# A change to a kernel

A Trainium2 kernel in raw Bass. Each change is traced through the code before it is run; then its result is given, and at the end why.

## The inputs

The reference program's inputs, by name, type and shape:

~~~text
x: float32 [8, 256, 256]
ctx_1024: float32 [8, 256, 256]
mask_BxS2_ff1: float32 [8, 256]
L0_xattn_W_Q: float32 [256, 256]
L0_xattn_b_Q: float32 [256]
L0_xattn_W_K: float32 [256, 256]
L0_xattn_b_K: float32 [256]
L0_xattn_W_V: float32 [256, 256]
L0_xattn_b_V: float32 [256]
L0_xattn_W_O: float32 [256, 256]
L0_xattn_b_O: float32 [256]
L0_ffn_gate_w: float32 [8, 256]
L0_ffn_expert_w: float32 [8, 256, 256]
L1_xattn_Wq: float32 [256, 256]
L1_xattn_bq: float32 [256]
L1_xattn_Wkv: float32 [256, 512]
L1_xattn_bkv: float32 [512]
L1_xattn_Wo: float32 [256, 256]
L1_xattn_bo: float32 [256]
L1_ffn_cn_w1: float32 [256, 256]
L1_ffn_cn_b1: float32 [256]
L1_ffn_cn_w2: float32 [256, 128]
L1_ffn_cn_b2: float32 [128]
L1_ffn_cn_w3: float32 [128, 64]
L1_ffn_cn_b3: float32 [64]
L1_ffn_cn_w4: float32 [64, 1]
L1_ffn_cn_b4: float32 [1]
L1_ffn_gc_w1: float32 [256, 128]
L1_ffn_gc_b1: float32 [128]
L1_ffn_gc_w2: float32 [128, 64]
L1_ffn_gc_b2: float32 [64]
L1_ffn_gc_w3: float32 [64, 1]
L1_ffn_gc_b3: float32 [1]
L1_ffn_adaptive_range: float32 [1]
L2_xattn_wq: float32 [256, 16]
L2_xattn_bq: float32 [16]
L2_xattn_wk: float32 [256, 16]
L2_xattn_bk: float32 [16]
L2_xattn_wv: float32 [256, 256]
L2_xattn_bv: float32 [256]
L2_xattn_wo: float32 [256, 256]
L2_xattn_bo: float32 [256]
L2_ffn_W_lin: float32 [256, 256]
L2_ffn_b_lin: float32 [256]
L2_ffn_gate_w: float32 [8, 256]
L2_ffn_left: float32 [8, 256, 4]
L2_ffn_right: float32 [8, 4, 256]
L3_xattn_Wq: float32 [256, 256]
L3_xattn_bq: float32 [256]
L3_xattn_Wk: float32 [256, 256]
L3_xattn_bk: float32 [256]
L3_xattn_Wv: float32 [256, 256]
L3_xattn_bv: float32 [256]
L3_ffn_w_gate: int32 [768, 256]
L3_ffn_w_up: int32 [768, 256]
L3_ffn_w_down: int32 [256, 768]
~~~

## The kernel

This version passes the check below. Parts that the changes do not touch are left out, as marked.

~~~python
import numpy as np
import concourse.bass as bass
from concourse import mybir
from contextlib import ExitStack
F32 = mybir.dt.float32
BF16 = mybir.dt.bfloat16
I32 = mybir.dt.int32
ALU = mybir.AluOpType
ACT = mybir.ActivationFunctionType
AX = mybir.AxisListType
P = 128
B, S, D = 8, 256, 256
LANES = 2
ITERS = B // LANES
T = S // P
KT = D // P
H, HD = 16, 16
GH = 4
ITEMS = LANES * H // GH
PARTS = 6
GROUPS = [(0, 3), (1, 2), (2, 1)]
KR = PARTS * HD
KM = KR + 2
E = 8
R = 4
HID = 768
HT = HID // P
LAYERS = 8
EPS = 1e-5
OFF = -1.0e30
def cantor_mask():
    idx = np.arange(S)
    d = np.abs(idx[:, None] - idx[None, :])
    x, ok = d.copy(), np.ones_like(d, dtype=bool)
    for _ in range(7):
        ok &= x % 3 != 1
        x //= 3
    ok &= x == 0
    return ok | (d <= 64)
PACK = [
# ... lines 41 to 56 left out
COLS, CUTS = {}, [0]
_at = 0
for _e in PACK:
    if _e == "cut":
        CUTS.append(_at)
    else:
        COLS[_e[0]] = (_at, _e[1], _e[2])
        _at += _e[2]
NCOLS = _at
CUTS.append(NCOLS)
IPACK = [("wg", KT * HID), ("wu", KT * HID), ("wd", HT * D)]
NI = sum(n for _, n in IPACK)
def program(nc, x_in, ctx_in, mask_in, pack, nomask, ipack, scratch, out):
    ctx = ExitStack()
    with ctx:
        def sb(name, shape, dt=F32):
            return ctx.enter_context(nc.sbuf_tensor(name, shape, dt))
        per = {}
        def sem(name, n=0):
            s = ctx.enter_context(nc.semaphore(name))
            per[s.name] = n
            return s
        def lane_sem(name, n):
            return [sem(f"{name}{b}", n) for b in range(LANES)]
        def nth(s, it, n):
            return it * per[s.name] + n
        w = sb("w", [P, NCOLS])
        wi = sb("wi", [P, NI])
        def W(name, *dims):
            at, p, n = COLS[name]
            v = w[0:p, at:at + n]
            return v.rearrange("p (a b) -> p a b", a=dims[0]) if dims else v
# ... lines 89 to 115 left out
        KA = [sb(f"KA{b}", [KM, H, S], BF16) for b in range(LANES)]
        QA = [sb(f"QA{b}", [KM, H, S], BF16) for b in range(LANES)]
# ... lines 118 to 122 left out
        PT = [sb(f"PT{i}", [P, GH, T, S]) for i in range(2)]
        OT = [sb(f"OT{i}", [P, S]) for i in range(2)]
# ... lines 125 to 149 left out
        AT = [sb(f"AT{b}", [P, KT, H]) for b in range(LANES)]
# ... lines 151 to 153 left out
        drep = [sb(f"drep{b}", [H, P]) for b in range(LANES)]
        sx = [sb(f"sx{b}", [P, KT, H]) for b in range(LANES)]
        mm = [sb(f"mm{b}", [H, D]) for b in range(LANES)]
        tw = [sb(f"tw{b}", [P, T, E * R]) for b in range(LANES)]
        twT = [h3T[b][0:E * R, :] for b in range(LANES)]
        v3 = resid
        rs = [sb(f"rs{b}", [P, T]) for b in range(LANES)]
        sg = attT
        hT = [PT[b][:, :, :, :].rearrange("p a b c -> p (a b) c") for b in range(LANES)]
        bank = [ctx.enter_context(nc.psum_tensor(f"bank{i}", [P, 512], F32)) for i in range(8)]
        dense = [[bank[4 * b + i] for i in range(4)] for b in range(LANES)]
        s_bank = [bank[i] for i in (0, 1, 7)]
        st_bank = [bank[i] for i in (2, 3, 5)]
        bank6b = bank[6][:, :].bitcast(BF16)
        w_in = [sem(f"w_in{n}") for n in range(len(CUTS) - 1)]
        wi_in = sem("wi_in")
        nomask_in = sem("nomask_in")
        small_ready = sem("small_ready")
        mask_ready = sem("mask_ready")
        ones_ready = sem("ones_ready")
        wi_ready = sem("wi_ready")
        x_in_s = lane_sem("x_in", 16)
        c_in_s = lane_sem("c_in", 16)
        m_in_s = lane_sem("m_in", 16)
        ctx_ps = lane_sem("ctx_ps", 1)
        ctx_t = lane_sem("ctx_t", 1)
        stats = lane_sem("stats", LAYERS)
        rstd_s = lane_sem("rstd_s", LAYERS)
        xh_s = lane_sem("xh_s", LAYERS)
        xhT_ps = lane_sem("xhT_ps", LAYERS)
        xhT_s = lane_sem("xhT_s", LAYERS)
        xb_s = lane_sem("xb_s", 5)
        x_new = lane_sem("x_new", LAYERS - 1)
        k_ps, v_ps, q_ps = (lane_sem(n, 2) for n in ("k_ps", "v_ps", "q_ps"))
        k_f, q_f, v_s = (lane_sem(n, 2) for n in ("k_f", "q_f", "v_s"))
        k_split, q_split = (lane_sem(n, 2) for n in ("k_split", "q_split"))
        k_out, q_out = (lane_sem(n, 2 * 16 * KT) for n in ("k_out", "q_out"))
        k_rows, q_rows = (lane_sem(n, 2 * 16 * len(GROUPS)) for n in ("k_rows", "q_rows"))
        attT_ps, attT_s, o_ps = (lane_sem(n, 2) for n in ("attT_ps", "attT_s", "o_ps"))
        NI2 = 2 * ITEMS
        s_ps = sem("s_ps", NI2 * GH)
        max_s = sem("max_s", NI2 * GH)
        mq_s = sem("mq_s", NI2)
        mT_ps = sem("mT_ps", NI2)
        negm_s = sem("negm_s", NI2)
        m_rows = [sem(f"m_rows{i}", NI2 * 16) for i in range(2)]
        st_ps = sem("st_ps", NI2 * GH)
        exp_s = sem("exp_s", NI2 * GH)
        pv_ps = sem("pv_ps", NI2)
        ot_s = sem("ot_s", NI2)
        otT_ps = sem("otT_ps", NI2)
        att_s = sem("att_s", NI2)
        gate_ps = lane_sem("gate_ps", 1)
        one_s = lane_sem("one_s", 1)
        ex_ps = lane_sem("ex_ps", T * 4)
        ex_used = lane_sem("ex_used", T * 4)
        oT_ps, oT_s = (lane_sem(n, 2) for n in ("oT_ps", "oT_s"))
        o_new = lane_sem("o_new", 3)
        n1_ps = lane_sem("n1_ps", 6)
        n1_s = lane_sem("n1_s", 6)
        n2_ps, n2_s, n3_ps, n3_s, n4_ps, n4_s = (lane_sem(n, 3) for n in ("n2_ps", "n2_s", "n3_ps", "n3_s", "n4_ps", "n4_s"))
        gc_ps, gc_s = (lane_sem(n, 4) for n in ("gc_ps", "gc_s"))
        third_pe, third_act, third_dve = lane_sem("third_pe", 7), lane_sem("third_act", 4), lane_sem("third_dve", 5)
        rank_pe, rank_act, rank_dve = lane_sem("rank_pe", 3), lane_sem("rank_act", 2), lane_sem("rank_dve", 2)
        last_pe, last_act, last_dve = lane_sem("last_pe", 6), lane_sem("last_act", 4), lane_sem("last_dve", 3)
        gu_ps, silu_s, hid_s = (lane_sem(n, HT) for n in ("gu_ps", "silu_s", "hid_s"))
        dn_ps = lane_sem("dn_ps", 1)
        stored = lane_sem("stored", 16)
        DVE_LINKS, ACT_LINKS, POOL_LINKS = 0, 0, 0
        dve_own = sem("dve_own")
        pool_own = sem("pool_own")
        block = ctx.enter_context(nc.Block())
        item = [(b, g) for b in range(LANES) for g in range(H // GH)]
        MHA = {0: dict(k="wk0", bk="bk0", v="wv0", bv="bv0", q="wq0", o="wo0", bo="bo0"),
               1: dict(k="wk1", bk="bk1", v="wv1", bv="bv1", q="wq1", o="wo1", bo="bo1")}
        LANE = range(LANES)
        @block.sync
        def _(sp):
            def load(n):
                sp.dma_start(w[:, CUTS[n]:CUTS[n + 1]], pack[:, CUTS[n]:CUTS[n + 1]]).then_inc(w_in[n], 16)
            for b in LANE:
                sp.dma_start(cin[b][:, :, :], ctx_in[b].rearrange("(t p) d -> p t d", p=P)).then_inc(c_in_s[b], 16)
            load(0)
            for b in LANE:
                sp.dma_start(xin[b][:, :, :], x_in[b].rearrange("(t p) d -> p t d", p=P)).then_inc(x_in_s[b], 16)
                sp.dma_start(mrow[b][:, :], mask_in[b:b + 1, :]).then_inc(m_in_s[b], 16)
            for i in range(2):
                sp.dma_start(OT[i][:, :], nomask[:, i * S:(i + 1) * S]).then_inc(nomask_in, 16)
            load(1)
            def write(parts, which, out_s, split_s, b, r, m):
                sp.wait_ge(split_s[b], nth(split_s[b], r, m + 1))
                for k in range(KT):
                    sp.dma_start(scratch[b, which, :, k * P:(k + 1) * P, :].rearrange("c p s -> p c s"),
                                 parts[b][:, k, :, :]).then_inc(out_s[b], 16)
            def read(dst, which, out_s, rows_s, b, r, m):
                sp.wait_ge(out_s[b], nth(out_s[b], r, 16 * KT * (m + 1)))
                at = 0
                for part, n in GROUPS:
                    src = scratch[b, which].rearrange("c (d h) s -> c d (h s)", h=H)
                    src = src[0:n] if which else src[part:part + 1].to_broadcast([n, HD, H * S])
                    sp.dma_start(dst[b][at * HD:(at + n) * HD, :, :].rearrange("p h s -> p (h s)"), src
                                 ).then_inc(rows_s[b], 16)
                    at += n
            def keys(r, m):
                for b in LANE:
                    write(kparts, 1, k_out, k_split, b, r, m)
                for b in LANE:
                    read(KA, 1, k_out, k_rows, b, r, m)
            def queries(b, r, m):
                write(qparts, 0, q_out, q_split, b, r, m)
                read(QA, 0, q_out, q_rows, b, r, m)
            keys(0, 0)
            for b in LANE:
                queries(b, 0, 0)
            load(2)
            sp.dma_start(wi[:, :].bitcast(I32), ipack).then_inc(wi_in, 16)
            for n in range(3, len(CUTS) - 1):
                load(n)
            with sp.Fori(0, ITERS) as it:
                for m in range(2):
                    if m:
                        keys(it, 1)
                        queries(0, it, 1)
                    for n, (b, g) in enumerate(item):
                        if m == 1 and n == 2:
                            queries(1, it, 1)
                        j = m * ITEMS + n
                        sp.wait_ge(negm_s, nth(negm_s, it, j + 1))
                        for c in range(2):
                            sp.dma_start(QA[b][KR + c:KR + c + 1, g * GH:(g + 1) * GH, :],
                                         negm[c * GH:(c + 1) * GH, j % 2, :]).then_inc(m_rows[j % 2], 16)
                    if m == 0:
                        for b in LANE:
                            nx = (it * LANES + LANES + b) % B
                            sp.wait_ge(third_pe[b], nth(third_pe[b], it, 2))
                            sp.dma_start(cin[b][:, :, :], ctx_in[bass.ds(nx, 1), :, :].rearrange("a (t p) d -> p (a t) d", p=P)
                                         ).then_inc(c_in_s[b], 16)
                            sp.wait_ge(xb_s[b], nth(xb_s[b], it, 1))
                            sp.dma_start(xin[b][:, :, :], x_in[bass.ds(nx, 1), :, :].rearrange("a (t p) d -> p (a t) d", p=P)
                                         ).then_inc(x_in_s[b], 16)
                keys(it + 1, 0)
                for b in LANE:
                    queries(b, it + 1, 0)
                for b in LANE:
                    sp.wait_ge(x_new[b], nth(x_new[b], it, LAYERS - 1))
                    sp.dma_start(out[bass.ds(it * LANES + b, 1), :, :].rearrange("a (t p) d -> p (a t) d", p=P),
                                 x[b][:, :, :]).then_inc(stored[b], 16)
                for b in LANE:
                    nx = (it * LANES + LANES + b) % B
                    sp.wait_ge(stored[b], nth(stored[b], it, 16))
                    sp.dma_start(mrow[b][:, :], mask_in[bass.ds(nx, 1), :]).then_inc(m_in_s[b], 16)
            for b in LANE:
                sp.wait_ge(stored[b], 16 * ITERS)
                sp.wait_ge(x_in_s[b], 16 * (ITERS + 1))
                sp.wait_ge(c_in_s[b], 16 * (ITERS + 1))
                sp.wait_ge(m_in_s[b], 16 * (ITERS + 1))
                sp.wait_ge(k_out[b], nth(k_out[b], ITERS, 16 * KT))
                sp.wait_ge(k_rows[b], nth(k_rows[b], ITERS, 16 * len(GROUPS)))
                sp.wait_ge(q_out[b], nth(q_out[b], ITERS, 16 * KT))
                sp.wait_ge(q_rows[b], nth(q_rows[b], ITERS, 16 * len(GROUPS)))
        @block.gpsimd
        def _(pool):
            chain = [0]
            per[pool_own.name] = POOL_N = 2 * LAYERS + 2 * 2
            def link(ins, it=None):
                chain[0] += 1
                ins.then_inc(pool_own, 1)
                pool.wait_ge(pool_own, chain[0] if it is None else base + it * POOL_N + chain[0])
            def norm(b, L, r, it):
                pool.wait_ge(stats[b], nth(stats[b], r, L + 1))
                link(pool.tensor_tensor(veps[b][:, :], mv[b][:, :, 1], epsm[:, :], ALU.add), it)
                pool.tensor_tensor(rstd[b][:, :], veps[b][:, :], powm[:, :], ALU.pow).then_inc(rstd_s[b], 1)
            def split_k(b, m, r, it):
                f, parts = k_of[m], kparts
                pool.wait_ge(k_f[b], nth(k_f[b], r, m + 1))
                pool.tensor_tensor(parts[b][:, :, 1, :], f[b][:, :, :], parts[b][:, :, 0, :], ALU.subtract)
                link(pool.tensor_tensor(f[b][:, :, :], f[b][:, :, :], parts[b][:, :, 0, :], ALU.subtract), it)
                pool.tensor_tensor(parts[b][:, :, 2, :], f[b][:, :, :], parts[b][:, :, 1, :],
                                   ALU.subtract).then_inc(k_split[b], 1)
            def prepare(r, it=None):
                for b in LANE:
                    norm(b, 0, r, it)
            link(pool.memset(powm[:, :], -0.5))
            link(pool.memset(epsm[:, :], EPS))
            prepare(0)
            for b in LANE:
                split_k(b, 0, 0, None)
            for b in LANE:
                link(pool.memset(vaug[b][:, :, :, HD:32], 0.0))
                pool.memset(vaug[b][:, :, :, HD:HD + 1], 1.0).then_inc(ones_ready, 1)
            base = chain[0]
            pool.wait_ge(w_in[2], 16)
            pool.wait_ge(wi_in, 16)
            pool.tensor_scalar(wi[:, :], wi[:, :].bitcast(I32), 1.0 / 127.0, None, ALU.mult).then_inc(wi_ready, 1)
            with pool.Fori(0, ITERS) as it:
                chain[0] = 0
                def plus(b, bias, src=x):
                    for t in range(T):
                        last = pool.tensor_tensor(xb[b][:, t, :], src[b][:, t, :], W(bias), ALU.add)
                    last.then_inc(xb_s[b], 1)
                for b in LANE:
                    pool.wait_ge(x_in_s[b], nth(x_in_s[b], it, 16))
                    plus(b, "bo0", xin)
                for b in LANE:
                    norm(b, 1, it, it)
                    pool.wait_ge(xh_s[b], nth(xh_s[b], it, 2))
                    pool.tensor_tensor(xb[b][:, :, :], x[b][:, :, :], xh[b][:, :, :], ALU.add).then_inc(xb_s[b], 1)
                pool.wait_ge(w_in[3], 16)
                norm(0, 2, it, it)
                for b in LANE:
                    split_k(b, 1, it, it)
                plus(0, "bo1")
                norm(1, 2, it, it)
                plus(1, "bo1")
                for b in LANE:
                    norm(b, 3, it, it)
                pool.wait_ge(w_in[4], 16)
                for L, bias in ((4, "bao"), (5, "blin"), (6, None), (7, None)):
                    for b in LANE:
                        norm(b, L, it, it)
                        if bias:
                            plus(b, bias)
                    if L == 6:
                        for b in LANE:
                            split_k(b, 0, it + 1, it)
                prepare(it + 1, it)
                assert chain[0] == POOL_N, chain[0]
        @block.scalar
        def _(act):
            act.wait_ge(w_in[0], 16)
            def keys(b, m, r, ps):
                act.wait_ge(k_ps[b], nth(k_ps[b], r, m + 1))
                for k in range(KT):
                    act.activation(kparts[b][:, k, 0, :], ps[:, k * S:(k + 1) * S], ACT.Identity,
                                   bias=W(MHA[m]["bk"])[:, k:k + 1])
                    last = act.activation(k_of[m][b][:, k, :], ps[:, k * S:(k + 1) * S], ACT.Identity,
                                          bias=W(MHA[m]["bk"])[:, k:k + 1])
                last.then_inc(k_f[b], 1)
            def context(b, r):
                act.wait_ge(ctx_ps[b], nth(ctx_ps[b], r, 1))
                act.copy(ctxT[b][:, :, :].rearrange("p k s -> p (k s)"), dense[b][2][:, :]).then_inc(ctx_t[b], 1)
            def turned(b, L, r):
                act.wait_ge(xhT_ps[b], nth(xhT_ps[b], r, L + 1))
                act.copy(xhT[b][:, :, :].rearrange("p k s -> p (k s)"), dense[b][0][:, :]).then_inc(xhT_s[b], 1)
            def queries(b, m, r):
                act.wait_ge(q_ps[b], nth(q_ps[b], r, m + 1))
                for k in range(KT):
                    last = act.activation(qf[b][:, k, :], dense[b][m][:, k * S:(k + 1) * S], ACT.Identity,
                                          bias=bqs[m][:, k:k + 1], scale=1.0 / HD ** 0.5)
                last.then_inc(q_f[b], 1)
            def third_exp(b, r):
                act.wait_ge(third_dve[b], nth(third_dve[b], r, 1))
                act.activation(kh[b][:, :, :], kz[b][:, :, :], ACT.Exp, scale=-1.0).then_inc(third_act[b], 1)
            def third_sums(b, r):
                act.wait_ge(third_pe[b], nth(third_pe[b], r, 2))
                act.copy(AT[b][:, :, :].rearrange("p k h -> p (k h)"), dense[b][3][:, 0:KT * H])
                act.copy(ks[b][:, :], dense[b][3][0:1, 64:64 + H]).then_inc(third_act[b], 1)
            def third_mm(b, r, ps):
                act.wait_ge(third_pe[b], nth(third_pe[b], r, 5))
                act.copy(mm[b][:, :], ps[0:H, 0:D]).then_inc(third_act[b], 1)
            for b in LANE:
                context(b, 0)
            for b in LANE:
                third_exp(b, 0)
            for b in LANE:
                keys(b, 0, 0, dense[b][2])
            for b in LANE:
# ... lines 421 to 429 left out
            with act.Fori(0, ITERS) as it:
                def evac_xhT(b, L):
                    turned(b, L, it)
                def evac_att(b, m):
                    act.wait_ge(attT_ps[b], nth(attT_ps[b], it, m + 1))
                    act.copy(attT[b][:, :, :].rearrange("p k s -> p (k s)"), dense[b][0][:, :]).then_inc(attT_s[b], 1)
                for m in range(2):
                    L = 2 * m
# ... lines 438 to 444 left out
                    for s in range(ITEMS + 5):
                        j = m * ITEMS + s
                        for h in range(GH):
                            if 0 <= s - 3 < ITEMS:
                                n = j - 3
                                act.wait_ge(st_ps, nth(st_ps, it, GH * n + h + 1))
                                if n >= 2 and h == 0:
                                    act.wait_ge(pv_ps, nth(pv_ps, it, n - 1))
                                act.activation(PT[n % 2][:, h, :, :].rearrange("p t s -> p (t s)"),
                                               st_bank[(GH * (s - 3) + h) % 3][:, :], ACT.Exp).then_inc(exp_s, 1)
                            if h == 1 and 0 <= s - 1 < ITEMS:
                                act.wait_ge(mT_ps, nth(mT_ps, it, j))
                                if j - 1 >= 2:
                                    act.wait_ge(m_rows[(j - 3) % 2], nth(m_rows[0], it, 32 * ((j - 3) // 2 + 1)))
                                act.copy(negm[:, (j - 1) % 2, :], bank6b[0:2 * GH, 512:512 + S]).then_inc(negm_s, 1)
                            if h == 1 and 0 <= s - 4 < ITEMS:
                                n = j - 4
                                act.wait_ge(pv_ps, nth(pv_ps, it, n + 1))
                                if n >= 2:
                                    act.wait_ge(otT_ps, nth(otT_ps, it, n - 1))
                                act.copy(OT[n % 2][:, :], bank[4][:, 0:S]).then_inc(ot_s, 1)
                        if m == 1 and s == 0:
                            evac_xhT(1, 2)
                        if m == 1 and s == 1:
                            queries(1, 1, it)
                        if s == 8:
# ... lines 471 to 476 left out
                def glob(b, n):
                    act.wait_ge(gc_ps[b], nth(gc_ps[b], it, n))
                    if n == 1:
                        ins = act.copy(gcT[b][:, :], dense[b][3][:, 0:KT])
                    elif n == 2:
                        ins = act.activation(g1[b][:, :], dense[b][3][:, 4:5], ACT.Gelu, bias=W("gb1"))
                    elif n == 3:
                        ins = act.activation(g2[b][:, :], dense[b][3][0:64, 8:9].to_broadcast([64, P]), ACT.Gelu, bias=W("gb2"))
                    else:
                        ins = act.activation(tg[b][:, :], dense[b][3][:, 12:13], ACT.Tanh, bias=hb3[:, :], scale=0.5)
                    ins.then_inc(gc_s[b], 1)
                def turn(b, c):
                    if c == 0 and b == 1:
                        evac_xhT(b, 3)
                    elif c:
                        act.wait_ge(oT_ps[b], nth(oT_ps[b], it, c))
                        act.copy(xhT[b][:, :, :].rearrange("p k s -> p (k s)"), dense[b][0][:, :]).then_inc(oT_s[b], 1)
# ... lines 494 to 510 left out
                def last_key(b):
                    act.wait_ge(last_pe[b], nth(last_pe[b], it, 1))
                    for k in range(KT):
                        last = act.activation(kf[b][:, k, :], dense[b][3][:, k * S:(k + 1) * S], ACT.Identity,
                                              bias=W("bk3")[:, k:k + 1])
                    last.then_inc(last_act[b], 1)
# ... lines 517 to 543 left out
                def turn_low_rank(b):
                    act.wait_ge(rank_pe[b], nth(rank_pe[b], it, 2))
                    act.copy(twT[b], dense[b][2][0:E * R, 0:S]).then_inc(rank_act[b], 1)
# ... lines 547 to 549 left out
                def last_query(b):
                    evac_xhT(b, 6)
                    act.wait_ge(last_pe[b], nth(last_pe[b], it, 3))
                    for k in range(KT):
                        last = act.activation(qf[b][:, k, :], dense[b][1][:, k * S:(k + 1) * S], ACT.Identity,
                                              bias=bqs[2][:, k:k + 1], scale=1.0 / HD ** 0.5)
                    last.then_inc(last_act[b], 1)
                def last_exp(b):
                    act.wait_ge(last_dve[b], nth(last_dve[b], it, 3))
                    for t in range(T):
                        last = act.activation(att[b][:, t, :], dense[b][0][:, t * S:(t + 1) * S], ACT.Exp,
                                              bias=m1[b][:, t:t + 1], accum_out=rs[b][:, t:t + 1])
                    last.then_inc(last_act[b], 1)
                def last_turn(b):
                    act.wait_ge(last_pe[b], nth(last_pe[b], it, 5))
                    act.copy(attT[b][:, :, :].rearrange("p k s -> p (k s)"), dense[b][1][:, :]).then_inc(last_act[b], 1)
                def next_keys(b):
                    act.wait_ge(q_out[b], nth(q_out[b], it, 2 * 16 * KT))
                    act.wait_ge(x_new[b], nth(x_new[b], it, 5))
                    keys(b, 0, it + 1, dense[b][2])
# ... lines 570 to 597 left out
        def _(dve):
            chain = [0]
            per[dve_own.name] = DVE_N = 140
            def link(ins, it=None, part=False):
                chain[0] += 1
                ins.then_inc(dve_own, 1)
                dve.wait_ge(dve_own, chain[0] if it is None else base + it * DVE_N + chain[0])
                if part:
                    dve.memset(junk[:, :], 0.0)
            def norm(b, L, it, src=x):
                for t in range(T):
                    last = dve.bn_stats(bst[b][:, t, :], src[b][:, t, :])
                link(last, it, part=True)
                for t in range(T):
                    last = dve.bn_aggr(mv[b][:, t, :], bst[b][:, t, :])
                last.then_inc(stats[b], 1)
            def norm2(b, L, r, src=x):
                dve.wait_ge(rstd_s[b], nth(rstd_s[b], r, L + 1))
                for t in range(T):
                    last = dve.tensor_scalar(xh[b][:, t, :], src[b][:, t, :], mv[b][:, t, 0:1], rstd[b][:, t:t + 1],
                                             ALU.subtract, ALU.mult)
                last.then_inc(xh_s[b], 1)
            def values(b, m, r):
                dve.wait_ge(v_ps[b], nth(v_ps[b], r, m + 1))
                ps = dense[b][2] if m == 0 else (dense[0][3], dense[1][1])[b]
                for t in range(T):
                    last = dve.tensor_tensor(
                        vaug[b][:, t, :, 0:HD], ps[:, t * D:(t + 1) * D].rearrange("p (h d) -> p h d", h=H),
                        W(MHA[m]["bv"]).rearrange("p (h d) -> p h d", h=H), ALU.add)
                last.then_inc(v_s[b], 1)
            def prepare(r, it=None):
                for b in LANE:
                    dve.wait_ge(x_in_s[b], nth(x_in_s[b], r, 16))
                    norm(b, 0, it, xin)
                for b in LANE:
                    norm2(b, 0, r, xin)
            def split_q(b, m, r, it):
                f, parts = qf, qparts
                dve.wait_ge(q_f[b], nth(q_f[b], r, m + 1))
                dve.wait_ge(k_out[b], nth(k_out[b], r, 16 * KT * (m + 1)))
                link(dve.tensor_copy(parts[b][:, :, 0, :], f[b][:, :, :]), it)
                link(dve.tensor_tensor(f[b][:, :, :], f[b][:, :, :], parts[b][:, :, 0, :], ALU.subtract), it)
                link(dve.tensor_copy(parts[b][:, :, 1, :], f[b][:, :, :]), it)
                dve.tensor_tensor(parts[b][:, :, 2, :], f[b][:, :, :], parts[b][:, :, 1, :], ALU.subtract).then_inc(q_split[b], 1)
            def third_z(b, r):
                dve.wait_ge(third_pe[b], nth(third_pe[b], r, 1))
                dve.tensor_tensor(kz[b][:, :, :].rearrange("p t h -> p (t h)"), dense[b][3][:, 0:T * H], W("bak"),
                                  ALU.add).then_inc(third_dve[b], 1)
            def third_sigmoid(b, r, it):
                dve.wait_ge(third_act[b], nth(third_act[b], r, 1))
                link(dve.tensor_scalar(kz[b][:, :, :], kh[b][:, :, :], 1.0, None, ALU.add), it)
                dve.reciprocal(kh[b][:, :, :], kz[b][:, :, :]).then_inc(third_dve[b], 1)
            def third_diagonal(b, r, it, ps):
                dve.wait_ge(third_pe[b], nth(third_pe[b], r, 3))
                link(dve.tensor_tensor(kvm[b], ps[0:H, 0:D], W("diag"), ALU.mult), it)
                link(dve.tensor_reduce(dg[b][:, :], kvm[b].rearrange("h (g d) -> h d g", d=HD), AX.X, ALU.add), it)
                dve.tensor_copy(drep[b][:, :].rearrange("h (g d) -> h g d", d=HD),
                                dg[b][:, :].unsqueeze(1).to_broadcast([H, P // HD, HD])).then_inc(third_dve[b], 1)
            def third_state(b, r, ps):
                dve.wait_ge(third_pe[b], nth(third_pe[b], r, 4))
                dve.tensor_tensor(sx[b][:, :, :], ps[:, 0:H].unsqueeze(1).to_broadcast([P, KT, H]),
                                  W("pick", KT), ALU.mult).then_inc(third_dve[b], 1)
# ... lines 660 to 691 left out
            with dve.Fori(0, ITERS) as it:
                chain[0] = 0
                def update(b, L, ps, out_s, n, early, k):
                    dve.wait_ge(out_s[b], nth(out_s[b], it, n))
                    if early:
                        dve.wait_ge(xb_s[b], nth(xb_s[b], it, k))
                    src = xb if early else x
                    ins = dve.tensor_tensor(x[b][:, :, :].rearrange("p t d -> p (t d)"), ps,
                                            src[b][:, :, :].rearrange("p t d -> p (t d)"), ALU.add)
                    ins.then_inc(x_new[b], 1)
                    dve.wait_ge(x_new[b], nth(x_new[b], it, max(L, 1)))
                def choose(b):
                    dve.wait_ge(gate_ps[b], nth(gate_ps[b], it, 1))
                    v = dense[b][1][:, 0:T * E].rearrange("p (t e) -> p t e", t=T)
                    link(dve.tensor_reduce(m1[b][:, :], v, AX.X, ALU.max), it)
                    for t in range(T):
                        last = dve.scalar_tensor_tensor(r1[b][:, t, :], v[:, t, :], m1[b][:, t:t + 1], W("desc"),
                                                        ALU.is_equal, ALU.mult)
                    link(last, it)
                    link(dve.tensor_reduce(m2[b][:, :], r1[b][:, :, :], AX.X, ALU.max), it)
                    for t in range(T):
                        last = dve.tensor_scalar(one[b][:, t, :], r1[b][:, t, :], m2[b][:, t:t + 1], None, ALU.is_equal)
                    last.then_inc(one_s[b], 1)
# ... lines 715 to 735 left out
                for m in range(2):
                    L = 2 * m
                    for s in range(ITEMS + 5):
                        j = m * ITEMS + s
                        for h in range(GH):
                            if s < ITEMS:
                                dve.wait_ge(s_ps, nth(s_ps, it, GH * j + h + 1))
                                dve.tensor_reduce(mx[:, j % 2, h, :], s_bank[(GH * s + h) % 3][:, :].rearrange("p (t s) -> p t s", t=T),
                                                  AX.X, ALU.max).then_inc(max_s, 1)
                            if h == 0 and 0 <= s - 5 < ITEMS:
                                n, (b, g) = j - 5, item[s - 5]
                                dve.wait_ge(otT_ps, nth(otT_ps, it, n + 1))
# ... lines 748 to 753 left out
                        if s < ITEMS:
# ... lines 755 to 759 left out
                            dve.scalar_tensor_tensor(mq[:, j % 2, :, 1, :], v, -1.0, mq[:, j % 2, :, 0, :],
                                                     ALU.mult, ALU.subtract).then_inc(mq_s, 1)
                        if m == 1 and s == 1:
                            split_q(1, 1, it, it)
                        if s == 10:
                            update(0, L, dense[0][1][:, :], o_ps, m + 1, True, 1 + 2 * m)
                            norm(0, L + 1, it)
                            norm2(0, L + 1, it)
                    update(1, L, dense[1][1][:, :], o_ps, m + 1, True, 1 + 2 * m)
                    norm(1, L + 1, it)
                    if m == 0:
# ... lines 771 to 810 left out
                def third_query(b):
                    dve.wait_ge(third_act[b], nth(third_act[b], it, 4))
                    dve.tensor_scalar(qh[b][:, :], qh[b][:, :], 0.5, 0.5, ALU.mult, ALU.add).then_inc(third_dve[b], 1)
                def last_value(b):
                    dve.wait_ge(last_pe[b], nth(last_pe[b], it, 2))
                    for t in range(T):
                        last = dve.tensor_tensor(v3[b][:, t, :], dense[b][3][:, t * D:(t + 1) * D], W("bv3"), ALU.add)
                    last.then_inc(last_dve[b], 1)
                def logits(b):
                    dve.wait_ge(rank_pe[b], nth(rank_pe[b], it, 1))
                    v = dense[b][1][:, 0:T * 40].rearrange("p (t e) -> p t e", t=T)
                    link(dve.tensor_copy(sc[b][:, :, :], v), it)
                    link(dve.tensor_reduce(m2[b][:, :], sc[b][:, :, 0:E], AX.X, ALU.max), it)
                    dve.tensor_scalar(m1[b][:, :], m2[b][:, :], -1.0, None, ALU.mult).then_inc(rank_dve[b], 1)
# ... lines 825 to 853 left out
                norm2(1, 4, it)
                update(0, 4, dense[0][0][:, :], third_pe, 7, True, 4)
                norm(0, 5, it)
                third_query(1)
                norm2(0, 5, it)
                dve.wait_ge(w_in[4], 16)
                last_value(0)
                update(1, 4, dense[1][0][:, :], third_pe, 7, True, 4)
                norm(1, 5, it)
                logits(0)
# ... lines 864 to 867 left out
                def low_rank(b):
                    dve.wait_ge(rank_pe[b], nth(rank_pe[b], it, 3))
                    dve.wait_ge(xb_s[b], nth(xb_s[b], it, 5))
                    for t in range(T):
                        last = dve.tensor_tensor(x[b][:, t, :], dense[b][3 - 3 * t][:, 0:D], xb[b][:, t, :], ALU.add)
                    last.then_inc(x_new[b], 1)
                    dve.wait_ge(x_new[b], nth(x_new[b], it, 5))
                    norm(b, 6, it)
                def last_max(b):
                    dve.wait_ge(last_pe[b], nth(last_pe[b], it, 4))
                    link(dve.tensor_reduce(m2[b][:, :], dense[b][0][:, :].rearrange("p (t s) -> p t s", t=T), AX.X, ALU.max), it)
                    dve.tensor_scalar(m1[b][:, :], m2[b][:, :], -1.0, None, ALU.mult).then_inc(last_dve[b], 1)
# ... lines 880 to 893 left out
                def last_update(b):
                    dve.wait_ge(last_act[b], nth(last_act[b], it, 3))
                    link(dve.reciprocal(m2[b][:, :], rs[b][:, :]), it)
                    dve.wait_ge(last_pe[b], nth(last_pe[b], it, 6))
                    for t in range(T):
                        last = dve.scalar_tensor_tensor(x[b][:, t, :], dense[b][3][:, t * D:(t + 1) * D], m2[b][:, t:t + 1],
                                                        x[b][:, t, :], ALU.mult, ALU.add)
                    last.then_inc(x_new[b], 1)
                    dve.wait_ge(x_new[b], nth(x_new[b], it, 6))
                    norm(b, 7, it)
# ... lines 904 to 924 left out
                for b in LANE:
                    update(b, 7, dense[b][3][:, :], dn_ps, 1, False, 0)
                assert chain[0] == DVE_N, chain[0]
        @block.tensor
        def _(pe):
            pe.wait_ge(w_in[0], 16)
            def project_T(ps, name, src, rows=KT):
                for k in range(rows):
                    for kk in range(KT):
                        last = pe.matmul(ps[:, k * S:(k + 1) * S], W(name, KT)[:, kk, k * P:(k + 1) * P],
                                         src[:, kk, :], start=(kk == 0), stop=(kk == KT - 1))
                return last
            def project(ps, name, src):
                for t in range(T):
                    for kk in range(KT):
                        last = pe.matmul(ps[:, t * D:(t + 1) * D], src[:, kk, t * P:(t + 1) * P],
                                         W(name, KT)[:, kk, :], start=(kk == 0), stop=(kk == KT - 1))
                return last
            def transpose_all(ps, src):
                for k in range(KT):
                    for t in range(T):
                        last = pe.transpose(ps[:, k * S + t * P:k * S + (t + 1) * P], src[:, t, k * P:(k + 1) * P], ident)
                return last
            def keep_warm(ps, n):
                for _ in range(n):
                    pe.matmul(ps[:, :], identb[:, :], maskb[:, :, :].rearrange("p t s -> p (t s)"), start=True, stop=True)
            def context(b, r):
                pe.wait_ge(c_in_s[b], nth(c_in_s[b], r, 16))
                transpose_all(dense[b][2], cin[b]).then_inc(ctx_ps[b], 1)
            def keys(b, r):
                pe.wait_ge(ctx_t[b], nth(ctx_t[b], r, 1))
                project_T(dense[b][2], "wk0", ctxT[b]).then_inc(k_ps[b], 1)
            def values(b, r):
                pe.wait_ge(k_f[b], nth(k_f[b], r, 1))
                project(dense[b][2], "wv0", ctxT[b]).then_inc(v_ps[b], 1)
            def turn_x(b, L, r):
                pe.wait_ge(xh_s[b], nth(xh_s[b], r, L + 1))
                transpose_all(dense[b][0], xh[b]).then_inc(xhT_ps[b], 1)
            def queries(b, m, r):
                pe.wait_ge(xhT_s[b], nth(xhT_s[b], r, 2 * m + 1))
                project_T(dense[b][m], MHA[m]["q"], xhT[b]).then_inc(q_ps[b], 1)
            def third_z(b, r):
                pe.wait_ge(ctx_t[b], nth(ctx_t[b], r, 1))
                for t in range(T):
                    for kk in range(KT):
                        last = pe.matmul(dense[b][3][:, t * H:(t + 1) * H], ctxT[b][:, kk, t * P:(t + 1) * P],
                                         W("ak", KT)[:, kk, :], start=(kk == 0), stop=(kk == KT - 1))
                last.then_inc(third_pe[b], 1)
            def third_sums(b, r):
                pe.wait_ge(third_dve[b], nth(third_dve[b], r, 2))
                for k in range(KT):
                    for t in range(T):
                        pe.matmul(dense[b][3][:, k * H:(k + 1) * H], cin[b][:, t, k * P:(k + 1) * P], kh[b][:, t, :],
                                  start=(t == 0), stop=(t == T - 1))
                for t in range(T):
                    last = pe.matmul(dense[b][3][0:1, 64:64 + H], W("ones")[:, 0:1], kh[b][:, t, :],
                                     start=(t == 0), stop=(t == T - 1))
                last.then_inc(third_pe[b], 1)
            def third_kv(b, r, ps):
                pe.wait_ge(third_act[b], nth(third_act[b], r, 2))
                for kk in range(KT):
                    pe.matmul(ps[0:H, 0:D], AT[b][:, kk, :], W("av", KT)[:, kk, :], start=(kk == 0), stop=False)
                pe.matmul(ps[0:H, 0:D], ks[b][:, :], W("bav"), start=False, stop=True).then_inc(third_pe[b], 1)
            def third_state(b, r, ps):
                pe.wait_ge(third_dve[b], nth(third_dve[b], r, 3))
                pe.matmul(ps[:, 0:H], drep[b][:, :], W("tri"), start=True, stop=True).then_inc(third_pe[b], 1)
            def third_mm(b, r, ps):
                pe.wait_ge(third_dve[b], nth(third_dve[b], r, 4))
                for kk in range(KT):
                    last = pe.matmul(ps[0:H, 0:D], sx[b][:, kk, :], W("ao", KT)[:, kk, :],
                                     start=(kk == 0), stop=(kk == KT - 1))
                last.then_inc(third_pe[b], 1)
# ... lines 997 to 1017 left out
            with pe.Fori(0, ITERS) as it:
                def norm(b, L):
                    turn_x(b, L, it)
                def turn_att(b, m):
                    pe.wait_ge(att_s, nth(att_s, it, m * ITEMS + (b + 1) * ITEMS // LANES))
                    transpose_all(dense[b][0], att[b]).then_inc(attT_ps[b], 1)
                def att_out(b, m):
                    pe.wait_ge(attT_s[b], nth(attT_s[b], it, m + 1))
                    project(dense[b][1], MHA[m]["o"], attT[b]).then_inc(o_ps[b], 1)
                def gate(b):
                    pe.wait_ge(xhT_s[b], nth(xhT_s[b], it, 2))
                    for t in range(T):
                        for kk in range(KT):
                            last = pe.matmul(dense[b][1][:, t * E:(t + 1) * E], xhT[b][:, kk, t * P:(t + 1) * P],
                                             W("gate0", KT)[:, kk, :], start=(kk == 0), stop=(kk == KT - 1))
                    last.then_inc(gate_ps[b], 1)
                def experts(b, n):
                    t, i = n // 4, n % 4
                    if n >= 2:
                        pe.wait_ge(ex_used[b], nth(ex_used[b], it, n - 1))
                    for kk in range(KT):
                        last = pe.matmul(dense[b][2 + i % 2][:, :], xhT[b][:, kk, t * P:(t + 1) * P],
                                         W("exp0", KT)[:, kk, i * 512:(i + 1) * 512],
                                         start=(kk == 0), stop=(kk == KT - 1))
                    last.then_inc(ex_ps[b], 1)
                def glob(b, n):
# ... lines 1044 to 1054 left out
                    elif n == 3:
                        last = pe.matmul(dense[b][3][0:64, 8:9], W("gw2"), g1[b][:, :], start=True, stop=True)
                    else:
                        last = pe.matmul(dense[b][3][:, 12:13], g2[b][:, :], W("gw3"), start=True, stop=True)
                    last.then_inc(gc_ps[b], 1)
                def net(b, c, layer):
# ... lines 1061 to 1078 left out
                    elif layer == 3:
                        pe.wait_ge(n2_s[b], nth(n2_s[b], it, c + 1))
                        pe.matmul(dense[b][1][0:64, 0:S], W("cw3"), h2T[b][:, :], start=True, stop=True).then_inc(n3_ps[b], 1)
                    else:
                        pe.wait_ge(n3_s[b], nth(n3_s[b], it, c + 1))
                        for t in range(T):
                            last = pe.matmul(dense[b][2][:, t:t + 1], h3T[b][:, t * P:(t + 1) * P], W("cw4"),
                                             start=True, stop=True)
                        last.then_inc(n4_ps[b], 1)
                pe.wait_ge(w_in[1], 16)
# ... lines 1089 to 1091 left out
                for m in range(2):
                    L = 2 * m
                    for s in range(ITEMS + 5):
                        j = m * ITEMS + s
                        for h in range(GH):
                            if s < ITEMS:
                                b, g = item[s]
                                hh = g * GH + h
                                if g == 0 and h == 0:
                                    pe.wait_ge(k_rows[b], nth(k_rows[b], it, 16 * len(GROUPS) * (m + 1)))
                                    pe.wait_ge(q_rows[b], nth(q_rows[b], it, 16 * len(GROUPS) * (m + 1)))
                                if s == 0 and h == 2:
                                    pe.wait_ge(third_act[1], nth(third_act[1], it, 3))
                                    if m == 0:
# ... lines 1106 to 1111 left out
                                for t in range(T):
                                    last = pe.matmul(ps[:, t * S:(t + 1) * S], QA[b][0:KR, hh, t * P:(t + 1) * P],
                                                     KA[b][0:KR, hh, :], start=True, stop=(m == 0))
                                    if m == 1:
                                        last = pe.matmul(ps[:, t * S:(t + 1) * S], identb[:, :], maskb[:, t, :],
                                                         start=False, stop=True)
                                last.then_inc(s_ps, 1)
                            if 0 <= s - 3 < ITEMS:
                                n, (b, g) = j - 3, item[s - 3]
                                hh = g * GH + h
                                if h == 0:
                                    pe.wait_ge(m_rows[n % 2], nth(m_rows[0], it, 32 * (n // 2 + 1)))
                                if n % ITEMS == 0 and h == 0:
                                    pe.wait_ge(v_s[0], nth(v_s[0], it, m + 1))
                                    pe.wait_ge(third_act[0], nth(third_act[0], it, 3))
# ... lines 1127 to 1129 left out
                                for t in range(T):
                                    last = pe.matmul(ps[:, t * S:(t + 1) * S], KA[b][0:KM, hh, t * P:(t + 1) * P],
                                                     QA[b][0:KM, hh, :], start=True, stop=(m == 0))
                                    if m == 1:
                                        last = pe.matmul(ps[:, t * S:(t + 1) * S], identb[:, :], maskb[:, t, :],
                                                         start=False, stop=True)
                                last.then_inc(st_ps, 1)
                            if h == 0 and 0 <= s - 4 < ITEMS:
                                n, (b, g) = j - 4, item[s - 4]
                                if g == 0:
# ... lines 1140 to 1148 left out
                                last.then_inc(pv_ps, 1)
                            if m == 1 and s == 1 and h == 1:
                                pe.wait_ge(v_s[1], nth(v_s[1], it, 2))
                                queries(1, 1, it)
                            if h == 1 and 0 <= s - 1 < ITEMS:
                                n = j - 1
                                pe.wait_ge(mq_s, nth(mq_s, it, n + 1))
# ... lines 1156 to 1163 left out
                        if 0 <= s - 4 < ITEMS:
# ... lines 1165 to 1171 left out
                            last.then_inc(otT_ps, 1)
                        if m == 1 and s == 1:
                            keep_warm(bank[4], 4)
                        if m == 1 and s == 0:
                            norm(1, 2)
                        if s == 8:
# ... lines 1178 to 1215 left out
                def turn(b, c):
                    if c:
                        keep_warm(dense[b][0], 5)
                        pe.wait_ge(o_new[b], nth(o_new[b], it, c))
                        transpose_all(dense[b][0], (o2 if c == 1 else xh)[b]).then_inc(oT_ps[b], 1)
                    elif b == 1:
                        keep_warm(bank[7], 4)
                        norm(1, 3)
                def last_key(b):
                    pe.wait_ge(gc_s[b], nth(gc_s[b], it, 4))
                    project_T(dense[b][3], "wk3", ctxT[b]).then_inc(last_pe[b], 1)
                def last_value(b):
                    pe.wait_ge(last_act[b], nth(last_act[b], it, 1))
                    project(dense[b][3], "wv3", ctxT[b]).then_inc(last_pe[b], 1)
                def third_query(b):
                    norm(b, 4)
                    pe.wait_ge(xhT_s[b], nth(xhT_s[b], it, 5))
                    for kk in range(KT):
                        last = pe.matmul(dense[b][1][0:H, 0:S], W("aq", KT)[:, kk, :], xhT[b][:, kk, :],
                                         start=(kk == 0), stop=(kk == KT - 1))
                    last.then_inc(third_pe[b], 1)
                def third_out(b):
                    pe.wait_ge(third_dve[b], nth(third_dve[b], it, 5))
                    pe.wait_ge(third_act[b], nth(third_act[b], it, 3))
                    for t in range(T):
                        last = pe.matmul(dense[b][0][:, t * D:(t + 1) * D], qh[b][:, t * P:(t + 1) * P], mm[b][:, :],
                                         start=True, stop=True)
                    last.then_inc(third_pe[b], 1)
                def logits(b):
                    pe.wait_ge(xhT_s[b], nth(xhT_s[b], it, 6))
                    for t in range(T):
                        for kk in range(KT):
                            last = pe.matmul(dense[b][1][:, t * 40:(t + 1) * 40], xhT[b][:, kk, t * P:(t + 1) * P],
                                             W("gl", KT)[:, kk, :], start=(kk == 0), stop=(kk == KT - 1))
                    last.then_inc(rank_pe[b], 1)
                def linear(b):
                    pe.wait_ge(last_dve[b], nth(last_dve[b], it, 1))
                    for t in range(T):
                        for kk in range(KT):
                            pe.matmul(dense[b][3 - 3 * t][:, 0:D], xhT[b][:, kk, t * P:(t + 1) * P], W("lin", KT)[:, kk, :],
                                      start=(kk == 0), stop=False)
                def turn_low_rank(b):
                    pe.wait_ge(rank_dve[b], nth(rank_dve[b], it, 2))
                    for t in range(T):
                        last = pe.transpose(dense[b][2][0:E * R, t * P:(t + 1) * P], tw[b][:, t, :], ident)
                    last.then_inc(rank_pe[b], 1)
                def low_rank(b):
                    pe.wait_ge(rank_act[b], nth(rank_act[b], it, 2))
                    for t in range(T):
                        last = pe.matmul(dense[b][3 - 3 * t][:, 0:D], twT[b][:, t * P:(t + 1) * P], W("right"),
                                         start=False, stop=True)
                    last.then_inc(rank_pe[b], 1)
                for c in range(3):
# ... lines 1269 to 1306 left out
                def last_query(b):
                    pe.wait_ge(xhT_s[b], nth(xhT_s[b], it, 7))
                    project_T(dense[b][1], "wq3", xhT[b]).then_inc(last_pe[b], 1)
                def last_scores(b):
                    pe.wait_ge(last_act[b], nth(last_act[b], it, 2))
                    pe.wait_ge(last_dve[b], nth(last_dve[b], it, 2))
                    for t in range(T):
                        ps = dense[b][0][:, t * S:(t + 1) * S]
                        for kk in range(KT):
                            pe.matmul(ps, qf[b][:, kk, t * P:(t + 1) * P], kf[b][:, kk, :], start=(kk == 0), stop=False)
                        last = pe.matmul(ps, W("ones")[0:1, :], mrow[b][:, :], start=False, stop=True)
                    last.then_inc(last_pe[b], 1)
                def last_turn(b):
                    pe.wait_ge(last_act[b], nth(last_act[b], it, 3))
                    transpose_all(dense[b][1], att[b]).then_inc(last_pe[b], 1)
                def last_out(b):
                    pe.wait_ge(last_act[b], nth(last_act[b], it, 4))
                    for t in range(T):
                        for kk in range(T):
                            last = pe.matmul(dense[b][3][:, t * D:(t + 1) * D], attT[b][:, kk, t * P:(t + 1) * P],
                                             v3[b][:, kk, :], start=(kk == 0), stop=(kk == T - 1))
                    last.then_inc(last_pe[b], 1)
# ... lines 1329 to 1349 left out
                for b in LANE:
                    pe.wait_ge(xhT_s[b], nth(xhT_s[b], it, 8))
                wg = wi[:, 0:KT * HID].rearrange("p (k n) -> p k n", k=KT)
                wu = wi[:, KT * HID:2 * KT * HID].rearrange("p (k n) -> p k n", k=KT)
                wd = wi[:, 2 * KT * HID:NI].rearrange("p (k n) -> p k n", k=HT)
                pe.wait_ge(wi_ready, 1)
                for k in range(HT):
# ... lines 1357 to 1381 left out
def tiles(a):
    k, n = a.shape
    return a.reshape(k // P, P, n).transpose(1, 0, 2).reshape(P, -1)
def column(v):
    return v.reshape(-1, P).T
def everywhere(v):
    return np.broadcast_to(v.reshape(1, -1), (P, v.size))
def packed(a):
# ... lines 1390 to 1392 left out
    parts = {
# ... lines 1394 to 1412 left out
        "bak": np.tile(everywhere(a["L2_xattn_bk"]), (1, T)), "av": tiles(a["L2_xattn_wv"]),
# ... lines 1414 to 1430 left out
def kernel(**inputs):
    import concourse.bacc as bacc
    from concourse.bass_utils import run_bass_kernel_spmd
    a = {k: np.asarray(v) for k, v in inputs.items()}
    arrays = {
# ... lines 1436 to 1439 left out
        "nomask": tiles(np.where(cantor_mask(), np.float32(0), np.float32(OFF)).astype(np.float32)),
        "ipack": np.ascontiguousarray(np.concatenate(
            [tiles(a["L3_ffn_w_gate"].T), tiles(a["L3_ffn_w_up"].T), tiles(a["L3_ffn_w_down"].T)], 1)),
    }
    nc = bacc.Bacc("TRN2", target_bir_lowering=False, num_devices=1)
    aps = [nc.dram_tensor(n, v.shape, mybir.dt.from_np(v.dtype), kind="ExternalInput").ap() for n, v in arrays.items()]
    scratch = nc.dram_tensor("scratch", (LANES, 2, 3, D, S), BF16).ap()
    out = nc.dram_tensor("out", (B, S, D), F32, kind="ExternalOutput").ap()
# ... lines 1448 to 1451 left out
~~~

## The check

Each version is built for the chip and then run in the instruction-level simulator with its race detector on. The run must end, and the outputs must be finite and agree with the reference within bounds. A version can fail by a data race, a semaphore race, a deadlock, NaN or inf, wrong values, a read of memory that it has not written, or a refusal by the build. The simulator fills memory that was never written with NaN and refuses most reads of bytes that still belong to an earlier tile.

## Change 1, to the kernel above

~~~diff
--- before.py
+++ after.py
@@ -267,9 +267,8 @@
                 queries(b, 0, 0)
             load(2)
             sp.dma_start(wi[:, :].bitcast(I32), ipack).then_inc(wi_in, 16)
-            for n in range(3, len(CUTS) - 1):
-                load(n)
-            with sp.Fori(0, ITERS) as it:
+            LOADS = {4: 3, 9: 4}
+            def a_round(it, first):
                 for m in range(2):
                     if m:
                         keys(it, 1)
@@ -277,6 +276,8 @@
                     for n, (b, g) in enumerate(item):
                         if m == 1 and n == 2:
                             queries(1, it, 1)
+                        if first and m == 0 and n in LOADS:
+                            load(LOADS[n])
                         j = m * ITEMS + n
                         sp.wait_ge(negm_s, nth(negm_s, it, j + 1))
                         for c in range(2):
@@ -302,6 +303,9 @@
                     nx = (it * LANES + LANES + b) % B
                     sp.wait_ge(stored[b], nth(stored[b], it, 16))
                     sp.dma_start(mrow[b][:, :], mask_in[bass.ds(nx, 1), :]).then_inc(m_in_s[b], 16)
+            a_round(0, True)
+            with sp.Fori(1, ITERS) as it:
+                a_round(it, False)
             for b in LANE:
                 sp.wait_ge(stored[b], 16 * ITERS)
                 sp.wait_ge(x_in_s[b], 16 * (ITERS + 1))
~~~

### Trace

1. The diff, hunk by hunk.
   - Hunk 1 removes `for n in range(3, len(CUTS) - 1): load(n)` from the sync prologue. It adds `LOADS = {4: 3, 9: 4}` and turns the loop body into `a_round(it, first)`. Touched: `w` columns from `CUTS[3]` on, and `w_in[3]`, `w_in[4]` and any later ones.
   - Hunk 2 adds `if first and m == 0 and n in LOADS: load(LOADS[n])` before the `negm_s` wait of an item.
   - Hunk 3 calls `a_round(0, True)` and then runs `sp.Fori(1, ITERS)`. Touched: the round index in every `nth`, the `bass.ds` offsets and the `nx` values.

2. Does the peel in hunk 3 keep the counts? `ITERS = 8 // 2 = 4`, so the old rounds were 0, 1, 2, 3. The new ones are 0 in Python, then 1, 2, 3 in the loop.
   - At `it = 0`, `nth(negm_s, 0, j + 1)` is j + 1. At `it = 1`, with `per = NI2 = 16`, it is 16 + j + 1. At `it = 3` it is 48 + j + 1.
   - `nx = (it * LANES + LANES + b) % B` gives 2, 3 in round 0, then 4, 5, and in the last round 8 % 8 = 0 and 1.
   - `out[bass.ds(it * LANES + b, 1)]` starts at 0 and 1 in round 0.
   - `keys(it + 1, 0)` gives 1 in round 0.
   The indices match the former ones, and the tail waits such as `16 * (ITERS + 1)` still see one load per round plus the prologue's. The other engines keep their own `Fori(0, ITERS)` and meet sync only through these counts.

3. Which `n` does hunk 2 reach? `ITEMS = LANES * H // GH = 2 * 16 // 4 = 8`, and `item = [(b, g) for b in range(LANES) for g in range(H // GH)]` holds 2 * 4 = 8 pairs. `enumerate(item)` therefore yields n = 0, 1, ..., 7.
   - First trips: n = 0, 1, 2, 3 are not in `LOADS`.
   - Middle trip: n = 4 is a key, so `load(3)` is issued after the waits for `negm_s` at 1 to 4.
   - Last trip: n = 7 is not a key.
   Key 9 is outside 0..7. With `m == 1` the test `m == 0` is false, and n restarts at 0 there too. No trip issues `load(4)`.

4. Is group 4 loaded elsewhere? The prologue issues `load(0)`, `load(1)`, `load(2)` and no more. The sync block is printed whole, and `w_in` is incremented only by `.then_inc(w_in[n], 16)` inside `load`. In the former version `range(3, len(CUTS) - 1)` covered 4, because `w_in` has `len(CUTS) - 1` entries and the code indexes `w_in[4]`. So `w_in[4]` now stays at 0.

5. Who waits for it? GpSimd in round 0 has `pool.wait_ge(w_in[4], 16)` after `norm(b, 3, it, it)`. VectorE has `dve.wait_ge(w_in[4], 16)` before `last_value(0)`. The Trainium skill's page on debugging Trainium hangs names unsatisfiable semaphore waits as a usual cause; here 0 never reaches 16.
   - GpSimd stops before `norm(b, 4, ...)`, so `rstd_s[b]` does not reach 5.
   - VectorE's `norm2` for layer 4 waits on `nth(rstd_s[b], 0, 5)` and cannot pass, even before its own `w_in[4]` wait.
   - `x_new[b]` then never reaches `LAYERS - 1 = 7`.
   - Sync's `sp.wait_ge(x_new[b], nth(x_new[b], 0, 7))` in `a_round(0, True)` holds too. Even before that, `keys(1, 0)` needs `k_split`, which GpSimd signals only after the wait.
   No later round could supply the load: `first` is False there.

6. Does the delayed `load(3)` stall something earlier? It needs `negm_s` at 4, which comes from the first attention's scores. GpSimd's `pool.wait_ge(w_in[3], 16)` follows `xh_s` at 2, a value that follows the first attention, so that wait has no cycle. Other readers of group 3 lie partly in left-out lines; the verdict does not need them.

7. Could an access race come before the hang? `load(3)` writes its own columns `CUTS[3]:CUTS[4]` of `w`, disjoint from groups 0 to 2. An unwaited reader of group 3, or of the unwritten group 4, is not ruled out by the printed lines alone; GpSimd's `plus(b, "bao")` and VectorE's `last_value` stand behind the `w_in[4]` waits. The DMA itself keeps the shape and operands of the earlier one.

8. Weighing: the peel is sound, and moving group 3 shows no cycle. The missing group 4 is certain on every schedule: its key exceeds the last item index, and two engines wait for an increment that no instruction gives. The forecast is a hang in the first round, at GpSimd's `w_in[4]` wait.

Verdict before the run: it deadlocks (chance of passing: 2 in 100).

### Result

The version deadlocked.

~~~text
DeadlockException: Deadlock detected!
simulate(): machine quiescent with 42 timeline(s) still parked — deadlock:
  core 0 I-1193: parked on SemWait { wait: SyncWait { sync_type: semaphore, id: 208, ant_name: Some("gc_ps0"), wait_mode: sem_ge_reg, wait_value: None, wait_reg: Some("Activation_tmp_1190") }, receive_overhead_ns: 8 }
  core 0 I-178: parked on SemWait { wait: SyncWait { sync_type: semaphore, id: 147, ant_name: Some("k_split0"), wait_mode: sem_ge_imm, wait_value: Some(3), wait_reg: None }, receive_overhead_ns: 0 }
  core 0 I-2363: parked on SemWait { wait: SyncWait { sync_type: semaphore, id: 164, ant_name: Some("o_ps1"), wait_mode: sem_ge_reg, wait_value: None, wait_reg: Some("DVE_tmp_2011") }, receive_overhead_ns: 11 }
  core 0 I-4331: parked on SemWait { wait: SyncWait { sync_type: semaphore, id: 104, ant_name: Some("w_in4"), wait_mode: sem_ge_imm, wait_value: Some(16), wait_reg: None }, receive_overhead_ns: 29 }
[cut]
~~~

## Trying a fix

Steps 3 and 4 found it: key 9 never matches, so the message's `w_in4` wait for 16 cannot end. Its `k_split0` wait for 3 is sync's `keys(1, 0)`, past all 16 items. The repair must issue `load(4)`; counting items over both attentions makes 9 reachable.

~~~diff
--- before.py
+++ after.py
@@ -277,7 +277,7 @@
                         if m == 1 and n == 2:
                             queries(1, it, 1)
-                        if first and m == 0 and n in LOADS:
-                            load(LOADS[n])
                         j = m * ITEMS + n
+                        if first and j in LOADS:
+                            load(LOADS[j])
                         sp.wait_ge(negm_s, nth(negm_s, it, j + 1))
                         for c in range(2):
~~~

Test and lookup both use `j`, so item 4 still issues `load(3)` and item 9, `m = 1` and `n = 1`, issues `load(4)` once. Sync got past item 15 without group 4 in the failed run, so no wait for it can block item 9. The `w_in[4]` waits keep readers behind the transfer. Remaining risks are a further group beyond 4, since `PACK` is left out, and an unguarded reader or later fault that the deadlock hid. Chance of passing: 90 in 100.

The patched version passed the check.

The patched version passed, so the run confirms that `load(4)` reaches its waiters when issued at `j = 9`, and that no fault stood behind the deadlock in this check; it was not run on a chip. The patch cures the fault and gives up nothing of the change: both loads stay among the items of round 0, group 4 in the second attention. The printed code shows no other place to mend.

## Why change 1 failed

The rule is the code's: a wait needs an increment that some instruction issues. Before the change, `for n in range(3, len(CUTS) - 1)` protected these lines, since it issued every remaining group before the loop began. A chip would hang too (not run): the Trainium skill's page on debugging Trainium hangs names unsatisfiable semaphore waits as a usual cause.

The trace in hindsight. The forecast of a deadlock was right. Step 3 decided it, and step 4 shows no other load of group 4.

False is step 8's "at GpSimd's `w_in[4]` wait". GpSimd is held earlier, at `norm(1, 3)`: `stats[1]` cannot reach 4 while VectorE is parked on `o_ps1` in the second attention. For the same reason step 8's "two engines wait" for that increment is false: neither GpSimd nor VectorE reaches its printed `w_in[4]` wait. The parked wait is likely TensorE's, in left-out lines; without TensorE, `o_ps1` and `gc_ps0` do not rise.

Step 5's chain has the same fault: it starts at GpSimd's wait and stops VectorE at `norm2` for layer 4, which VectorE never reaches. Its `keys(1, 0)` hold is confirmed by the message.

Step 6 is borne out for GpSimd: sync is past `keys(0, 1)`, which needs `k_split` at 2, and GpSimd gives that only after its `w_in[3]` wait. Step 2 is borne out by the patched version, which keeps the peeled round and passes.

To carry over. When a prologue load is moved into a loop under a table of trip indices, check every key against the loop's last index, and that each load the table replaced is still issued, at a place that does not itself depend on a wait for its semaphore.
